# A change to a kernel

A Trainium2 kernel in raw Bass. Each change is traced through the code before it is run; then its result is given, and at the end why.

## The inputs

From the reference program:

~~~python
kernel_name = 'mk_gnn_preln_d4_gnn_r8_d6eeb2'
~~~

The reference program's inputs, by name, type and shape:

~~~text
x: float32 [1250, 512]
src: int32 [21250]
dst: int32 [21250]
edge_attr_128: float32 [21250, 128]
edge_weight: float32 [21250]
edge_weight1: float32 [21250, 1]
L0_gnn_W_self: float32 [512, 512]
L0_gnn_W_neigh: float32 [512, 512]
L0_gnn_bias: float32 [512]
L0_gnn_gamma: float32 [512]
L0_gnn_beta: float32 [512]
L1_gnn_W1: float32 [512, 256]
L1_gnn_b1: float32 [256]
L1_gnn_W2: float32 [256, 512]
L1_gnn_b2: float32 [512]
L2_gnn_W1: float32 [512, 640]
L2_gnn_b1: float32 [512]
L2_gnn_W2: float32 [512, 512]
L2_gnn_b2: float32 [512]
L2_gnn_W_ih: float32 [1536, 512]
L2_gnn_W_hh: float32 [1536, 512]
L2_gnn_b_ih: float32 [1536]
L2_gnn_b_hh: float32 [1536]
L2_gnn_gamma: float32 [512]
L2_gnn_beta: float32 [512]
L2_gnn_run_mean: float32 [512]
L2_gnn_run_var: float32 [512]
L3_gnn_W: float32 [512, 512]
L3_gnn_b: float32 [512]
~~~

## The kernel

This version passes the check below. Parts that the changes do not touch are left out, as marked.

~~~python
from contextlib import ExitStack
import numpy as np
import concourse.bass as bass
from concourse import mybir
F32 = mybir.dt.float32
I32 = mybir.dt.int32
F32R = mybir.dt.float32r
BF16 = mybir.dt.bfloat16
ALU = mybir.AluOpType
ACT = mybir.ActivationFunctionType
AX_X = mybir.AxisListType.X
P = 128
# ... lines 13 to 20 left out
JV = E // P
REST = E - JV * P
COL = 8
J = -(-(JV + 1) // COL) * COL
PAIR = 2 * P
CELLS = NT * NT
CELL_CHUNKS = (E + CELLS * (P - 1)) // P
CELL_CHUNKS = -(-CELL_CHUNKS // 8) * 8
# ... lines 29 to 31 left out
SPARE = 2
SPAN = 512 // (CELLS + 1)
SPANS = -(-J // SPAN)
# ... lines 35 to 43 left out
EARLY = CELL_CHUNKS // TURN // COL
def at_least(eng, semaphore, value):
    if not isinstance(value, int) or value > 0:
        eng.wait_ge(semaphore, value)
def numbered(names):
    return {name: n for n, name in enumerate(names)}
def build_gnn(nc, x_in, src_in, dst_in, attr_in, w_in, w1_in, w_self, w_neigh, b0, gamma0, beta0,
              w1_1, b1_1, w2_1, b2_1, w1_2, b1_2, w2_2, b2_2, w_ih, w_hh, b_ih, b_hh,
              gamma2, beta2, mean2, var2, w_3, b_3, out):
    cell_rows = nc.dram_tensor("cell_rows", (P * (CELL_CHUNKS + SPARE), 4), F32, kind="Internal").ap()
# ... lines 54 to 62 left out
    c_dram = [nc.dram_tensor(f"c{k}", (P, D), F32, kind="Internal").ap() for k in range(3)]
    z_dram = nc.dram_tensor("z", (P, NT * D), F32, kind="Internal").ap()
    ys_dram = nc.dram_tensor("ys", (P, NT * D), F32, kind="Internal").ap()
    adj3_dram = nc.dram_tensor("adj3", (P, AW), F32, kind="Internal").ap()
    w1e_dram = nc.dram_tensor("wt_w1e", (P, D), F32, kind="Internal").ap()
    with ExitStack() as ctx:
        def sb(name, shape, dt=F32):
            return ctx.enter_context(nc.sbuf_tensor(name, shape, dt))
        def sem(name):
            return ctx.enter_context(nc.semaphore(name))
        def sb_under(name, shape, dt):
            with nc.sbuf_tensor(name, shape, dt) as tensor:
                return tensor
        low = sb_under("low", [P, 4 * D + 4 * P], F32R)
        hot_dst = low[:, 4 * D:].rearrange("p (c f) -> p c f", c=4)
        low_part = low[:, 0:4 * D].rearrange("p (c f) -> p c f", c=4)
        parts3 = sb_under("parts3", [P, 2 * NT * D + 4 * NT * P], F32R)
        h3 = parts3[:, 0:2 * NT * D].rearrange("p (a s f) -> p a s f", a=2, s=NT)
        a3 = parts3[:, 2 * NT * D:].rearrange("p (b a s d) -> p b a s d", b=2, a=2, s=NT)
        def sb_behind(words, name, shape, dt):
            with nc.sbuf_tensor(name + "_before", [P, words], F32):
                return sb_under(name, shape, dt)
        gru_low = [sb_behind(low.shape[1] + b * KT * D, f"gru_low{b}", [P, KT, D], F32R) for b in range(6)]
        over_rows = low.shape[1] + 6 * KT * D + 4 * D
        turned_parts = sb_behind(low.shape[1] + 6 * KT * D, "turned_parts", [P, 2, 2, KT, P], F32R)
        agg_low = sb_behind(2 * AW - 8 * D, "agg_low", [P, 2, KT, P], F32R)
        spare_high = sb_behind(over_rows, "spare_high", [P, 9, D], F32R)
        arena = sb("arena", [P, 2 * AW + 3 * NT * D])
        adj = arena[:, 0:2 * AW]
        matrices = arena[:, 0:3 * AW].rearrange("p (m f) -> p m f", m=3)
        nodes = arena[:, 2 * AW:].rearrange("p (a t d) -> p a t d", a=3, t=NT)
        xs = nodes[:, 0]
        h = nodes[:, 1]
        g = arena[:, 2 * AW + 2 * NT * D:]
        ws_high = sb_under("ws_high", [P, 2, KT, D], F32R)
        ws = sb("ws", [P, 2, KT, D])
        high = sb_under("high", [P, 4, D], F32R)
        tiles = sb("tiles", [P, 4, D])
        vec = sb("vec", [P, 3, D])
        free = sb("free", [P, 2 * D + 2 * P])
        cellm = free[:, 0:CELL_CHUNKS * 4].rearrange("p (c w) -> p c w", c=CELL_CHUNKS)
        pay1 = sb("pay1", [P, J, 4])
        idx1 = sb("idx1", [P, J], I32)
        idx2 = sb("idx2", [P, J], I32)
        pay2 = sb("pay2", [P, J, 2])
        ident = sb("ident", [P, P])
        iota1 = sb("iota1", [P, P])
        ones = sb("ones", [P, 1])
        stats = sb("stats", [P, 6])
        mv = sb("mv", [P, NT, 2])
        rstd = sb("rstd", [P, NT])
        one_mv = sb("one_mv", [P, 2])
        one_rstd = sb("one_rstd", [P, 1])
        deg = sb("deg", [P, 2 * NT])
        invc = sb("invc", [P, NT])
        dinv = sb("dinv", [P, NT])
        dmask = sb("dmask", [P, NT])
        tabf = sb("tabf", [P, 4])
# ... lines 121 to 128 stand in the diff
        B1 = CELLS + 1
        B2 = NT + 1
        O_PARTS = [0, 9, 18, 27, SPANS]
        BATCHES = [0, 2, 6, 14, 24, SPANS]
        scur = [0]
        def sort_part(words, dt=F32):
            a = adj[:, scur[0]:scur[0] + words]
            scur[0] += words
            return a if dt is F32 else a.bitcast(dt)
        oh1 = sort_part(B1 * J // 2, BF16).rearrange("p (j b) -> p j b", j=J)
        picked = sort_part(2 * SPAN * B1).rearrange("p (a j b) -> p a j b", a=2, j=SPAN)
        row_of = sort_part(SPANS * P // 2, BF16).rearrange("p (g m) -> p g m", g=SPANS)
        later = sort_part((P + SPANS) // 2 + 1, BF16)
        below = sort_part(P // 2, BF16)
        ones_b = sort_part(P // 2, BF16)
        base_b = sort_part(B1 + 1, BF16)
        base_hi, base_lo = base_b[:, 0:B1], base_b[:, B1 + 1:2 * B1 + 1]
        oh = sort_part(B2 * J // 2, BF16).rearrange("p (b j) -> p b j", b=B2)
        cs = sort_part(B2 * J // 2, BF16).rearrange("p (b j) -> p b j", b=B2)
        sel = sort_part(B2 * J)
        assert scur[0] <= 2 * AW
        xf = xs.rearrange("p t d -> p (t d)")
        cursor = [0]
        def temp(words, dt=F32):
            a = xf[:, cursor[0]:cursor[0] + words]
            cursor[0] += words
            return a if dt is F32 else a.bitcast(dt)
        srci, dsti = temp(J, I32), temp(J, I32)
        t_i = temp(J, I32)
        t_j = temp(J, I32)
        st_f, dt_f = temp(J), temp(J)
        cell_b = temp(J // 2).bitcast(BF16)
        dt_b = temp(J // 2).bitcast(BF16)
        wt_t, w1t_t = temp(J), temp(J)
        sum_a, sum_b = temp(J), temp(J)
        iob = temp(52).bitcast(BF16)
        iob_f = temp(J)
        tri = temp(P)
        onesq = temp(P)
        ptot = temp(B2)
        pcum = temp(B2)
        before = temp(B1)
        base_i = temp(B1, I32)
        base_t = temp(B1, I32)
        cnts = temp(B1)
        cnti = temp(B1, I32)
        nsup = temp(B1)
        endp = temp(B1)
        offs = temp(B1)
        pidx = temp(3)
        cmp_t = temp(B1)
        assert cursor[0] <= NT * D
        assert GROUP * P + GROUP // 2 * 3 * P <= arena.shape[1] - 3 * AW
        spare = arena[:, 3 * AW:]
        ohs = spare[:, 0:GROUP * P].rearrange("p (c s) -> p c s", c=GROUP)
        ohd_a = spare[:, GROUP * P:(GROUP + 12) * P].rearrange("p (c m d) -> p c m d", c=4, m=3)
        ohd_b = tiles[:].rearrange("p b f -> p (b f)")[:, 0:12 * P].rearrange("p (c m d) -> p c m d", c=4, m=3)
        deg_parts = spare[:, 0:2 * NT * P].rearrange("p (m t d) -> p m t d", m=2, t=NT)
# ... lines 187 to 196 left out
        y0 = tiles[:, 2:4]
        hT = tiles[:, 0:2].rearrange("p b (k n) -> p b k n", k=KT)
        g1 = g[:, 0:NT * DH].rearrange("p (t f) -> p t f", t=NT)
        x1 = g[:, NT * DH:2 * NT * DH].rearrange("p (t f) -> p t f", t=NT)
        a1 = tiles[:, 2, :].rearrange("p (b f) -> p b f", b=2)
        a1T = tiles[:, 3, :].rearrange("p (b k n) -> p b k n", b=2, k=2)
        y1 = tiles[:, 0:2]
        w1_front = vec[:, 0].rearrange("p (k f) -> p k f", k=2)
        w1_back = pay1[:].rearrange("p j w -> p (j w)")[:, 0:2 * DH].rearrange("p (k f) -> p k f", k=2)
# ... lines 206 to 214 left out
        rows = adj_part(GROUP * D).rearrange("p (c f) -> p c f", c=GROUP)
        erow = adj_part(GROUP * EW).rearrange("p (c f) -> p c f", c=GROUP)
        erow_far = ws[:, 1].rearrange("p k f -> p (k f)")[:, 0:GROUP * EW].rearrange("p (c f) -> p c f", c=GROUP)
        erowT = adj_part(4 * P).rearrange("p (c f) -> p c f", c=4)
        w1e_sb = adj_part(D)
        def edge_rows(k, n=1):
            bank = erow if k % WIDE < GROUP else erow_far
            return bank[:, k % GROUP:k % GROUP + n]
        def lows(k):
            return k - k // 4
        hot_far = free[:, 2 * D:2 * D + 2 * P].rearrange("p (c f) -> p c f", c=2)
        gates = rows[:, 0:4]
        h2T_high, h2T_low = turned_parts[:, 0], turned_parts[:, 1]
        w1h_high, w1h_low = gru_low[0], gru_low[1]
        hT_high = high[:, 0:2].rearrange("p b (k n) -> p b k n", k=KT)
        acur[0] = 2 * AW - 8 * D
        vec2_start = acur[0]
        vec2 = adj_part(8 * D).rearrange("p (v f) -> p v f", v=8)
        assert acur[0] <= 2 * CELLS * P
        at3 = gru_end + 6 * D
        assert at3 >= parts3.shape[1] and at3 + 2 * NT * P <= vec2_start
        adj_part3 = adj[:, at3:at3 + 2 * NT * P].rearrange("p (b s d) -> p b s d", b=2, s=NT)
        b1_v, bx_v, by_v, bz_v, bw_v, cr_v, cz_v, cn_v = (vec2[:, k] for k in range(8))
        sc_v, sh_v = free[:, 0:D], free[:, D:2 * D]
        mean_v = vec[:, 2]
        var_v = tiles[:, 0]
        one_more = vec[:, 0]
        ering_high = sb_under("ering_high", [P, 2, D], F32R)
        ering = sb("ering", [P, COL, EW])
        assert over_rows + 9 * D <= vec2_start and low.shape[1] == (KT + 1) * D
        gru_high = [[ws_high[:, 0, k] for k in range(KT)],
                    [spare_high[:, 2 + k] for k in range(KT)],
                    [spare_high[:, n] for n in (0, 1, 6, 7)],
                    [ws_high[:, 1, k] for k in range(KT)],
                    [low[:, k * D:(k + 1) * D] for k in range(KT)],
                    [low[:, KT * D:(KT + 1) * D], spare_high[:, 8], ering_high[:, 0], ering_high[:, 1]]]
        loaded = sem("loaded")
        ends_loaded = sem("ends_loaded")
        edges_loaded = sem("edges_loaded")
        iota_ready = sem("iota_ready")
        sort_const = sem("sort_const")
        hot1_ready = sem("hot1_ready")
        weights_copied = sem("weights_copied")
        base_ready = sem("base_ready")
        raw_loaded = [sem(f"raw_loaded{k}") for k in range(2)]
        wt_stored = [sem(f"wt_stored{k}") for k in range(2)]
        vec_loaded = sem("vec_loaded")
        const_ready = sem("const_ready")
        zero_ready = sem("zero_ready")
        zeroed = sem("zeroed")
        cells_zeroed = sem("cells_zeroed")
        step = sem("step")
        totals_ready = sem("totals_ready")
        order_ready = [sem(f"order_ready{k}") for k in range(2)]
        sorted_all = sem("sorted_all")
        vec_folded = sem("vec_folded")
        x1_ready = sem("x1_ready")
        square_ready, root_ready = sem("square_ready"), sem("root_ready")
        sums_clear = sem("sums_clear")
# ... lines 274 to 281 stand in the diff
        e_scattered = [sem(f"e_scattered{k}") for k in range(COL)]
        x_free = sem("x_free")
        src_distance, src_hot = sem("src_distance"), sem("src_hot")
        dst_hot, weighted = sem("dst_hot"), sem("weighted")
        block_done, block_added = sem("block_done"), sem("block_added")
        adj3_stored = [sem(f"adj3_stored{k}") for k in range(4)]
        adj3_loaded = [sem(f"adj3_loaded{k}") for k in range(2)]
        deg_ready, dinv_ready = sem("deg_ready"), sem("dinv_ready")
        w2_loaded, m_stored = sem("w2_loaded"), sem("m_stored")
        b2_loaded, b2_ready = sem("b2_loaded"), sem("b2_ready")
        xe_loaded = [sem(f"xe_loaded{k}") for k in range(NT)]
        he_ready = sem("he_ready")
        he_stored = [sem(f"he_stored{k}") for k in range(4)]
        ye_stored = [sem(f"ye_stored{k}") for k in range(2)]
        z_loaded = [sem(f"z_loaded{k}") for k in range(2)]
        norm_ready = sem("norm_ready")
        ys_loaded = [sem(f"ys_loaded{k}") for k in range(2)]
        y_used = sem("y_used")
        high3, low3 = sem("high3"), sem("low3")
        p_loaded, w3_loaded = sem("p_loaded"), sem("w3_loaded")
        h_ready = sem("h_ready")
        w_loaded, w2_there = sem("w_loaded"), sem("w2_there")
        p_stored = [sem(f"p_stored{k}") for k in range(2)]
        g_ready = sem("g_ready")
        rows_passed = sem("rows_passed")
        g_landed = [sem(f"g_landed{k}") for k in range(GROUP)]
        erow_landed = [sem(f"erow_landed{k}") for k in range(WIDE // 4)]
        turned, turned_read = sem("turned"), sem("turned_read")
        hot_distance = sem("hot_distance")
        edge_mm, msg_added, high_ready, msg_ready = sem("edge_mm"), sem("msg_added"), sem("high_ready"), sem("msg_ready")
        hot_ready, summed, sums_added = sem("hot_ready"), sem("summed"), sem("sums_added")
        gru_loaded = sem("gru_loaded")
        weight_high, weight_low = sem("weight_high"), sem("weight_low")
        p_high, p_low = sem("p_high"), sem("p_low")
        w3_high, w3_low, agg_low_ready = sem("w3_high"), sem("w3_low"), sem("agg_low_ready")
        part_turned, part_high, part_low = sem("part_turned"), sem("part_high"), sem("part_low")
        b1_loaded = sem("b1_loaded")
        w1e_loaded = sem("w1e_loaded")
        vec2_loaded = sem("vec2_loaded")
        gate_in, gate_out = sem("gate_in"), sem("gate_out")
        x_done = sem("x_done")
        stored = sem("stored")
        blocks = [("w1h", 0), ("hh0", 0), ("hh1", 1), ("hh2", 2), ("w3", 0), ("ih0", 0), ("ih1", 1), ("ih2", 2),
                  ("neigh", 0), ("self", 0)]
        PREFIX2_AFTER = 5
        DINV_AFTER = 1
        BN_AFTER = 4
        BEHIND = 3
        act_jobs = []
        for n, (name, third) in enumerate(blocks):
            act_jobs += [("w", n, k) for k in range(5 if n == 0 else KT)]
            if name[0:2] == "ih":
                act_jobs += [("m", third, k) for k in range(KT)] + [("c", third)]
        for t in range(NT + 1):
            act_jobs += ([("hsT", t)] if t < NT else []) + ([("zs", t - 1)] if t else [])
        h1_jobs = ["deg0", "deg1", ("h1T", 0)]
        for t in range(NT):
            h1_jobs += ([("h1T", t + 1)] if t + 1 < NT else []) + [("g1", t)]
# ... lines 340 to 343 left out
        dve_jobs = ["before", "total"] + [("slot", g) for g in range(SPANS)] + ["prefix2", "tables"] + [("ys", t) for t in range(NT)]
# ... lines 345 to 373 left out
        def e_bank(k):
            return pb[(2, 3, 6, 7)[k % 4]]
        block = ctx.enter_context(nc.Block())
        def store_weights(sp, n):
            sp.wait_ge(act_read, wj[n])
            if n == 0:
                sp.dma_start(w1e_dram, tiles[:, 0]).then_inc(wt_stored[0], 16)
            sp.dma_start(wt_dram[blocks[n][0]], ws[:, n % 2].rearrange("p k f -> p (k f)")).then_inc(wt_stored[n % 2], 16)
        @block.sync
        def _(sp):
            def column(dst, src1d, done):
                sp.dma_start(dst[:, 0:JV], src1d[0:JV * P].rearrange("(p j) -> p j", j=JV)).then_inc(done, 16)
                sp.dma_start(dst[0:REST, JV:JV + 1], src1d[JV * P:E].rearrange("(p j) -> p j", j=1)).then_inc(done, 16)
            sp.wait_ge(const_ready, 1)
            column(srci, src_in, ends_loaded)
            column(dsti, dst_in, ends_loaded)
            column(wt_t, w_in, edges_loaded)
            column(w1t_t, w1_in.rearrange("e a -> (e a)"), edges_loaded)
            sp.wait_ge(zero_ready, 1)
            zc = (CELL_CHUNKS + SPARE) * 4
            sp.dma_start(cell_rows.rearrange("(p c) w -> p (c w)", p=P), h.rearrange("p t d -> p (t d)")[:, 0:zc]).then_inc(cells_zeroed, 16)
            for k in range(KT):
                sp.dma_start(b2_col[:, k:k + 1], b2_2[k * P:(k + 1) * P].rearrange("(p a) -> p a", a=1)).then_inc(b2_loaded, 16)
            zd = (DST_CHUNKS + SPARE) * EW
            part = zd // 6
            dz = dst_rows.rearrange("(p c) w -> p (c w)", p=P)
            for k in range(6):
                sp.dma_start(dz[:, k * part:(k + 1) * part], h.rearrange("p t d -> p (t d)")[:, 0:part]).then_inc(zeroed, 16)
            for n, (name, third) in enumerate(blocks):
                if n >= 2:
                    sp.wait_ge(for_act, wj[n - 2])
                wide = DE + D if name == "w1h" else D
                raw = raw_src[name]
                sp.dma_start(wst[:, n % 2, :, 0:wide],
                             raw[third * D:(third + 1) * D, :].rearrange("(o p) f -> p o f", p=P)).then_inc(raw_loaded[n % 2], 16)
                if n == 3:
                    sp.wait_ge(zeroed, 16 * 6)
                    sp.dma_start(w2_raw, w2_2.rearrange("(o p) f -> p o f", p=P)).then_inc(w2_loaded, 16)
                if 1 <= n <= len(stored_blocks):
                    store_weights(sp, n - 1)
                if n == len(blocks) - 1:
                    sp.wait_ge(b2_ready, 1)
                    for k, v in enumerate((b0, gamma0, beta0)):
                        sp.dma_start(vec[:, k], v.rearrange("(a f) -> a f", a=1).to_broadcast([P, D])).then_inc(vec_loaded, 16)
                    sp.wait_ge(sorted_all, 1)
                    sp.wait_ge(x_free, 1)
                    for t in range(NT):
                        m = P if t + 1 < NT else LAST
                        sp.dma_start(xs[0:m, t], x_in[t * P:t * P + m, :]).then_inc(xe_loaded[t], 16)
                if blocks[n - 2][0][0:2] == "ih":
                    gate = blocks[n - 2][1]
                    sp.wait_ge(act_read, A[("c", gate)] + 1)
                    sp.dma_start(wt_dram[f"m{gate}"], m_out.rearrange("p k f -> p (k f)")).then_inc(m_stored, 16)
                    sp.dma_start(c_dram[gate], c_out).then_inc(m_stored, 16)
            for t in range(1, NT + 2):
                if t <= NT:
                    sp.wait_ge(act_read, A[("zs", t - 1)] + 1)
                    sp.dma_start(z_dram[:, (t - 1) * D:t * D], he[:, (t - 1) % 4]).then_inc(he_stored[(t - 1) % 4], 16)
# ... lines 432 to 441 stand in the diff
            for q in range(2):
                sp.dma_start(ering[:, 4 * q:4 * q + 4, 0:DE], edge_v[:, 4 * q:4 * q + 4, :]).then_inc(e_loaded[q], 16)
            sp.wait_ge(for_dve, V[("ys", NT - 1)] + 1)
            for k in range(4):
                sp.wait_ge(he_stored[k], 16 * ((NT + 3 - k) // 4))
            sp.dma_start(ws[:].rearrange("p b k f -> p (b k f)"), z_dram[:, 0:2 * KT * D]).then_inc(z_loaded[0], 16)
            sp.wait_ge(dve_read, V[("ys", NT - 1)] + 1)
            w1_parts = w1_1.rearrange("(k p) f -> p k f", p=P)
            sp.dma_start(w1_front, w1_parts[:, 0:2]).then_inc(w_loaded, 16)
            sp.dma_start(w1_back, w1_parts[:, 2:4]).then_inc(w_loaded, 16)
            turns = J // COL
            def edge_turn(i, last):
                for q in range(2):
                    for k in range(4 * q, 4 * q + 4):
                        sp.wait_ge(e_scattered[k], 16 * i)
                    if not last or q == 0:
                        sp.dma_start(ering[:, 4 * q:4 * q + 4, 0:DE],
                                     edge_v[:, bass.ds(COL * i + 4 * q, 4), :]).then_inc(e_loaded[q], 16)
                    else:
                        k = JV - COL * i
                        sp.dma_start(ering[:, 4:k, 0:DE], edge_v[:, COL * i + 4:JV, :]).then_inc(e_loaded[q], 16)
                        sp.dma_start(ering[0:REST, k, 0:DE], attr_in[JV * P:E, :]).then_inc(e_loaded[q], 16)
            for i in range(1, EARLY):
                edge_turn(i, False)
            sp.wait_ge(block_added, CELL_CHUNKS)
            edges3 = [0, NT * D, (NT + 2 * KT) * D, 2 * NT * D, AW]
            def store3(k):
                part3 = slice(edges3[k], edges3[k + 1])
                sp.dma_start(adj3_dram[:, part3], matrices[:, 2, part3]).then_inc(adj3_stored[k], 16)
            store3(2)
            store3(0)
            sp.wait_ge(adj3_stored[2], 16)
            sp.dma_start(hf[:, 2 * KT * D:], z_dram[:, 2 * KT * D:]).then_inc(z_loaded[1], 16)
            store3(3)
            store3(1)
            for k in range(2):
                sp.wait_ge(ye_stored[k], 16 * (NT // 2))
            sp.wait_ge(adj3_stored[0], 16)
            for t in range(NT - 1):
                sp.dma_start(xs[:, t], x_in[t * P:(t + 1) * P, :]).then_inc(xe_loaded[t], 16)
            edge_turn(EARLY, False)
            sp.wait_ge(x_free, 2)
            sp.dma_start(xs[0:LAST, NT - 1], x_in[(NT - 1) * P:N, :]).then_inc(xe_loaded[NT - 1], 16)
            with sp.Fori(EARLY + 1, turns - 1) as i:
                edge_turn(i, False)
            edge_turn(turns - 1, True)
            sp.wait_ge(wt_stored[0], 16 * 4)
            sp.wait_ge(wt_stored[1], 16 * 2)
            sp.wait_ge(m_stored, 16 * 6)
            sp.wait_ge(for_dve, V[("a1", NT - 1)] + 1)
            sp.dma_start(b1_v, b1_2.rearrange("(a f) -> a f", a=1).to_broadcast([P, D])).then_inc(b1_loaded, 16)
            for v, row in ((bx_v, b_ih[0:D]), (by_v, b_ih[D:2 * D]), (bz_v, b_ih[2 * D:3 * D]),
                           (bw_v, b_hh[2 * D:3 * D]), (sc_v, gamma2), (sh_v, beta2)):
                sp.dma_start(v, row.rearrange("(a f) -> a f", a=1).to_broadcast([P, D])).then_inc(vec2_loaded, 16)
            sp.dma_start(mean_v, mean2.rearrange("(a f) -> a f", a=1).to_broadcast([P, D])).then_inc(vec2_loaded, 16)
            for v, k in ((cr_v, 0), (cz_v, 1), (cn_v, 2)):
                sp.dma_start(v, c_dram[k]).then_inc(vec2_loaded, 16)
            sp.dma_start(w1e_sb, w1e_dram).then_inc(w1e_loaded, 16)
# ... lines 500 to 504 left out
            def rows_turn(i, n=WIDE, between=None):
                for q in range(n // 4):
                    at_least(sp, turned, WIDE * i + 4 * q - 12)
                    sp.sem_inc(rows_passed, 1)
                    at_least(sp, msg_added, WIDE * i + 4 * q - 12)
                    sp.sem_inc(rows_passed, 1)
                    at_least(sp, hot_ready, WIDE * i + 4 * q - 12)
                    sp.sem_inc(rows_passed, 1)
                    sp.dma_start(edge_rows(4 * q, 4), edge_t[:, bass.ds(WIDE * i + 4 * q, 4), :]).then_inc(erow_landed[q], 16)
                    if between:
                        between(q)
            for t in range(NT):
                if t == NT // 2:
                    for k in range(COL):
                        sp.wait_ge(e_scattered[k], 16 * turns)
                    rows_turn(0)
                sp.wait_ge(dve_read, V[("p2", t)] + 1)
                sp.dma_start(p_rows[t * P:(t + 1) * P, :], tiles[:, 2 + t % 2]).then_inc(p_stored[t % 2], 16)
            gru_flat = gru_w.rearrange("p b k f -> p (b k f)")
            def gru_piece(n):
                c = bass.ds(GRU_PIECE * n, GRU_PIECE)
                sp.dma_start(gru_flat[:, c], gru_dram[:, c]).then_inc(gru_loaded, 16)
            whole = DST_CHUNKS // WIDE
            first_pieces = GRU_PIECES - 4 * (whole - 1)
            for n in range(first_pieces):
                gru_piece(n)
            with sp.Fori(1, whole) as i:
                rows_turn(i, WIDE, lambda q: gru_piece(4 * i + q + (first_pieces - 4)))
            rows_turn(whole, DST_CHUNKS % WIDE)
            sp.wait_ge(vec_folded, 1)
            sp.dma_start(vec[:, 2], b_3.rearrange("(a f) -> a f", a=1).to_broadcast([P, D])).then_inc(vec_loaded, 16)
            sp.wait_ge(for_dve, V[("hn", NT - 1)] + 1)
            def load_adj3(t):
                sp.dma_start(adj_part3[:, t % 2], adj3_dram.rearrange("p (t s d) -> p t s d", t=NT, s=NT)[:, t]
                             ).then_inc(adj3_loaded[t % 2], 16)
            load_adj3(0)
            load_adj3(1)
            sp.dma_start(ws[:, 0].rearrange("p k f -> p (k f)"), wt_dram["w3"]).then_inc(w3_loaded, 16)
            for t in range(2, NT):
                sp.wait_ge(low3, PARTS3[("matrix", t - 2)] + 1)
                load_adj3(t)
            for t in range(NT):
                n = P if t + 1 < NT else LAST
                sp.wait_ge(x_done, t + 1)
                sp.dma_start(out[t * P:t * P + n, :], xs[0:n, t]).then_inc(stored, 16)
            sp.wait_ge(stored, 16 * NT)
        @block.gpsimd
        def _(pool):
            def passed():
                pool.sem_inc(pool_passed, 1)
            nc.gpsimd.memset(srci, 0)
            nc.gpsimd.memset(dsti, NT * P)
            nc.gpsimd.memset(wt_t, 0.0)
            nc.gpsimd.memset(w1t_t, 0.0).then_inc(const_ready, 1)
            nc.gpsimd.iota(iob_f, [[1, J]], base=0, channel_multiplier=0,
                           allow_small_or_imprecise_dtypes=True)
            nc.gpsimd.iota(pidx, [[P, 3]], base=0, channel_multiplier=1,
                           allow_small_or_imprecise_dtypes=True).then_inc(iota_ready, 1)
            nc.gpsimd.memset(ident[:], 1.0).then_inc(const_ready, 1)
            nc.gpsimd.memset(tri, 1.0).then_inc(const_ready, 1)
            pool.wait_ge(const_ready, 3)
            nc.gpsimd.affine_select(out=ident[:], in_=ident[:], compare_op=ALU.is_equal, fill=0.0, base=0,
                                    pattern=[[1, P]], channel_multiplier=-1).then_inc(const_ready, 1)
            nc.gpsimd.affine_select(out=tri, in_=tri, compare_op=ALU.is_gt, fill=0.0, base=0,
                                    pattern=[[1, P]], channel_multiplier=-1).then_inc(const_ready, 1)
            nc.gpsimd.iota(iota1[:], [[1, P]], base=1, channel_multiplier=0,
                           allow_small_or_imprecise_dtypes=True).then_inc(const_ready, 1)
            nc.gpsimd.memset(onesq, 1.0).then_inc(const_ready, 1)
            nc.gpsimd.memset(ones[:], 1.0).then_inc(const_ready, 1)
            pool.wait_ge(cells_zeroed, 16)
# ... lines 575 to 608 stand in the diff
            turns = J // COL
            nc.gpsimd.memset(ering[:, :, DE + 2:EW], 0.0).then_inc(e_ready, 1)
            def prepare_edges(i, q):
                for k in range(4 * q, 4 * q + 4):
                    at_least(pool, e_scattered[k], 16 * i)
                passed()
                c = bass.ds(COL * i + 4 * q, 4)
                nc.gpsimd.tensor_copy(ering[:, 4 * q:4 * q + 4, DE:DE + 2], pay2[:, c, :]).then_inc(e_ready, 1)
                nc.gpsimd.tensor_copy(gidx[:, 4 * q:4 * q + 4], idx2[:, c]).then_inc(edges_indexed, 1)
            def edges_there(i, q, last=False):
                pool.wait_ge(e_loaded[q], 16 * i + (32 if last and q else 16))
                passed()
                pool.wait_ge(e_ready, 2 * i + q + 2)
                passed()
                pool.wait_ge(edges_indexed, 2 * i + q + 1)
                passed()
            def scatter_column(k):
                nc.gpsimd.indirect_dma_start(dst_rows[:, :], bass.IndirectOffsetOnAxis(gidx[:, k:k + 1], 0),
                                             ering[:, k, :], None).then_inc(e_scattered[k], 16)
            def weights_turn(i, with_column=None):
                for q in range(TURN // 2):
                    pool.wait_ge(dst_hot, TURN * i + 2 * q + 2)
                    hot = ohd(2 * q, 2)
                    nc.gpsimd.tensor_tensor(hot[:, :, 1:3], hot[:, :, 0:1].to_broadcast([P, 2, 2, P]),
                                            cellm[:, bass.ds(TURN * i + 2 * q, 2), 2:4].unsqueeze(3).to_broadcast([P, 2, 2, P]),
                                            ALU.mult).then_inc(weighted, 1)
                    if q == 1 and with_column is not None:
                        scatter_column(with_column)
            def weights_and_edges(i):
                for k in range(COL):
                    if k % 4 == 0:
                        prepare_edges(i, k // 4)
                        edges_there(i, k // 4)
                    weights_turn(COL * i + k, k)
            pool.wait_ge(cells_loaded, 16)
            for i in range(EARLY):
                weights_and_edges(i)
            for i in range(COL * EARLY, CELL_CHUNKS // TURN):
                weights_turn(i)
            def scatter_edges(i, q, last=False):
                prepare_edges(i, q)
                edges_there(i, q, last)
                for k in range(4 * q, 4 * q + 4):
                    scatter_column(k)
            with pool.Fori(EARLY, turns - 1) as i:
                scatter_edges(i, 0)
                scatter_edges(i, 1)
            scatter_edges(turns - 1, 0)
            scatter_edges(turns - 1, 1, True)
            pool.wait_ge(h_ready, 2 * NT)
            nc.gpsimd.memset(g, 0.0).then_inc(sums_clear, 1)
            for k in range(2):
                pool.wait_ge(p_stored[k], 16 * (NT // 2))
            def gather_turn(i, n=WIDE):
                for k in range(n):
                    if k % 4 == 0:
                        pool.wait_ge(erow_landed[k // 4], 16 * i + 16)
                        passed()
                    if k % 2 == 0:
                        at_least(pool, summed, WIDE * i + k - 6)
                        passed()
                    nc.gpsimd.indirect_dma_start(rows[:, k % GROUP, :], None, p_rows[:, :],
                                                 bass.IndirectOffsetOnAxis(edge_rows(k).bitcast(I32)[:, 0, DE:DE + 1], 0)
                                                 ).then_inc(g_landed[k % GROUP], 16)
            gather_turn(0)
            with pool.Fori(1, DST_CHUNKS // WIDE) as i:
# ... lines 675 to 677 left out
        def _(act):
# ... lines 679 to 686 left out
            nc.scalar.copy(pay1[:, :, 2], wt_t)
            nc.scalar.copy(pay1[:, :, 3], w1t_t).then_inc(weights_copied, 1)
            for n in range(len(blocks)):
# ... lines 690 to 699 left out
                if n == 0:
                    copy_job(("w", 0, 4), tiles[:, 0])
# ... lines 702 to 710 left out
            def one_hot_sources():
                def turn(i):
                    for q in range(TURN // 2):
                        at_least(act, block_done, TURN * i + 2 * q - 6)
                        for k in (2 * q, 2 * q + 1):
                            ins = nc.scalar.activation(ohs[:, k], iota1[:], ACT.Abs,
                                                       bias=cellm[:, bass.ds(TURN * i + k, 1), 0:1].rearrange("p a w -> p (a w)"))
# ... lines 718 to 722 left out
                with act.Fori(1, CELL_CHUNKS // TURN) as i:
# ... lines 724 to 811 left out
            def turned_copy(c, k):
                act.wait_ge(turned, c + 1)
                at_least(act, edge_mm, c - 3)
                nc.scalar.copy(erowT[:, k % 4], pb[k % 2][:, 0:P]).then_inc(turned_read, 1)
            def relu(c, k):
                act.wait_ge(msg_added, c + 1)
                at_least(act, summed, c - 3)
                row = rows[:, k % GROUP]
                nc.scalar.activation(row if k % 4 == WHOLE else high[:, k % 4], row, ACT.Relu).then_inc(high_ready, 1)
            def hot(c, k):
                act.wait_ge(turned, c + 1)
                nc.scalar.activation(hot_far[:, k % 2], iota1[:], ACT.Abs, bias=edge_rows(k)[:, 0, DE + 1:DE + 2]).then_inc(hot_distance, 1)
                at_least(act, summed, c - 3)
# ... lines 825 to 830 left out
            def turn(i, n, last):
                for k in range(n):
                    c = WIDE * i + k
                    if not last or k + 4 < n:
                        turned_copy(c + 4, k + 4)
                    if not last or k + 1 < n:
# ... lines 837 to 839 left out
            with act.Fori(1, DST_CHUNKS // WIDE) as i:
# ... lines 841 to 901 left out
        def _(pe):
            def to_act(job):
                at_least(pe, act_read, A[job] - 3)
                return act_bank(job)
            def to_dve(job):
                at_least(pe, dve_read, V[job] - 3)
# ... lines 908 to 918 left out
            def linear(job, parts, wide):
                b, done = (to_dve(job), for_dve) if job in V else (to_act(job), for_act)
                n = sum(x.shape[1] for x, _ in parts)
# ... lines 922 to 935 left out
            def columns(g):
                return min(SPAN, J - SPAN * g)
            def hot_span(g, n):
                return oh1[:, SPAN * g:SPAN * g + n].rearrange("p j b -> p (j b)")
            def count_span(g):
                n = columns(g) * B1
                for job, left in (("before", later[:, SPANS - 1 - g:SPANS - 1 - g + P]), ("total", ones_b)):
                    ins = nc.tensor.matmul(dve_bank(job)[:, 0:n], left, hot_span(g, columns(g)), start=g == 0, stop=g == SPANS - 1)
                    if g == SPANS - 1:
# ... lines 945 to 962 left out
            for n in range(len(blocks)):
                if n <= len(stored_blocks):
                    for g in range(4 * n, 4 * n + 4 if n < len(stored_blocks) else SPANS):
# ... lines 966 to 988 left out
            def build_blocks():
                def turn(i):
                    for k in range(TURN):
                        at_least(pe, block_added, TURN * i + k - 3)
# ... lines 993 to 998 left out
                with pe.Fori(1, CELL_CHUNKS // TURN) as i:
# ... lines 1000 to 1096 left out
            def t_edges(i, k):
                c = WIDE * i + k
                pe.wait_ge(erow_landed[k // 4], 16 * i + 16)
                at_least(pe, turned_read, c - 1)
                nc.tensor.transpose(pb[k % 2][:, 0:P], edge_rows(k)[:, 0, 0:DE], ident[:]).then_inc(turned, 1)
            def m_edges(i, k):
                c = WIDE * i + k
                pe.wait_ge(turned_read, c + 1)
                at_least(pe, msg_added, c - 3)
                nc.tensor.matmul(e_bank(k)[:], erowT[:, k % 4], w1e_sb, start=True, stop=True).then_inc(edge_mm, 1)
            def s_edges(i, k):
# ... lines 1108 to 1114 left out
                if k % 2 == 0:
                    at_least(pe, sums_added, WIDE // 2 * i + k // 2 - 1)
# ... lines 1117 to 1126 left out
            def turn(i, n, first, last):
                for k in range(n):
                    if not last or k + 4 < n:
                        t_edges(i + (k + 4) // WIDE, (k + 4) % WIDE)
                    if not last or k + 3 < n:
                        m_edges(i + (k + 3) // WIDE, (k + 3) % WIDE)
                    if not (first and k == 0):
# ... lines 1134 to 1136 left out
            with pe.Fori(1, turns) as i:
# ... lines 1138 to 1155 left out
            def three_products(t, job, parts, b, first, last):
                bank = to_dve((job, t)) if first else dve_bank((job, t))
                for k in range(KT):
# ... lines 1159 to 1161 left out
                    nc.tensor.matmul(bank[:], parts[0][:, k], high_w, start=first and k == 0, stop=False)
                    nc.tensor.matmul(bank[:], parts[0][:, k], low_w, start=False, stop=False)
                    ins = nc.tensor.matmul(bank[:], parts[1][:, k], high_w, start=False, stop=last and k == KT - 1)
                if last:
# ... lines 1166 to 1178 left out
            def sum_rows3(t, rows_of, first, last):
                b = to_dve(("agg3", t)) if first else dve_bank(("agg3", t))
                pe.wait_ge(low3, PARTS3[("matrix", t)] + 1)
                for k in rows_of:
                    if t == 0:
                        pe.wait_ge(low3, PARTS3[("row", k)] + 1)
                    for left, right in ((0, 0), (0, 1), (1, 0)):
                        ins = nc.tensor.matmul(b[:], a3[:, t % 2, left, k], h3[:, right, k],
                                               start=first and k == rows_of[0] and left + right == 0,
                                               stop=last and k == rows_of[-1] and left == 1)
                if last:
# ... lines 1190 to 1192 left out
            def turn3(t):
                pe.wait_ge(dve_read, V[("agg3", t)] + 1)
                turn_tile(("agg3T", t), tiles[:, 2 + t % 2])
# ... lines 1196 to 1210 left out
        def _(dve):
# ... lines 1212 to 1225 left out
            vts(later[:, 0:SPANS + P], iob_f[:, 0:SPANS + P], float(SPANS), None, ALU.is_ge)
# ... lines 1227 to 1233 left out
            for q in range(len(O_PARTS) - 1):
                c = slice(SPAN * O_PARTS[q], min(SPAN * O_PARTS[q + 1], J))
# ... lines 1236 to 1238 left out
            vts(row_of, iob_f[:, 0:SPANS].unsqueeze(2).to_broadcast([P, SPANS, P]), pidx[:, 0:1], None, ALU.is_equal)
# ... lines 1240 to 1244 left out
            vts(pay1[:, :, 0], st_f, 1.0, -1.0, ALU.add, ALU.mult)
            link(vts(pay1[:, :, 1], dt_f, 1.0, None, ALU.add))
            def whole(b):
                return b[:, 0:SPAN * B1].rearrange("p (j b) -> p b j", j=SPAN)
            dve.wait_ge(for_dve, V["before"] + 1)
            nc.vector.tensor_reduce(before, whole(dve_bank("before")), AX_X, ALU.add).then_inc(dve_read, 1)
# ... lines 1251 to 1266 left out
            for n in range(len(BATCHES) - 1):
                c = slice(SPAN * BATCHES[n], min(SPAN * BATCHES[n + 1], J))
                for span in range(BATCHES[n], BATCHES[n + 1]):
                    k = min(SPAN, J - SPAN * span)
                    dve.wait_ge(for_dve, V[("slot", span)] + 1)
                    vtt(picked[:, span % 2, 0:k], dve_bank(("slot", span))[:, 0:k * B1].rearrange("p (j b) -> p j b", j=k),
                        oh1[:, SPAN * span:SPAN * span + k], ALU.mult).then_inc(dve_read, 1)
                    dve.wait_ge(dve_read, V[("slot", span)] + 1)
                    link(nc.vector.tensor_reduce(sum_a[:, SPAN * span:SPAN * span + k], picked[:, span % 2, 0:k], AX_X, ALU.add))
# ... lines 1276 to 1281 left out
                nc.vector.tensor_copy(idx1[:, c], sum_a[:, c]).then_inc(order_ready[0], 1)
# ... lines 1283 to 1288 left out
            nc.vector.tensor_copy(pay2[:].bitcast(I32)[:, :, 0], srci)
            link(vts(pay2[:, :, 1], dt_f, 1.0, -1.0, ALU.add, ALU.mult))
            def places(buckets, bucket_of, chunks, unit, job, idx, tab_cols, width, ready):
                ohb, csb = oh[:, 0:buckets], cs[:, 0:buckets]
                link(vtt(ohb, iob[:, 0:buckets].unsqueeze(2).to_broadcast([P, buckets, J]),
                         bucket_of.unsqueeze(1).to_broadcast([P, buckets, J]), ALU.is_equal))
# ... lines 1295 to 1297 left out
                link(nc.vector.tensor_copy(pcum[:, 0:buckets], csb[:, :, J - 1]))
# ... lines 1299 to 1318 left out
                for lo in range(0, J, width):
# ... lines 1320 to 1335 left out
            places(B2, dt_b, DST_CHUNKS, PAIR, "prefix2", idx2, [3], J, order_ready[1])
# ... lines 1337 to 1389 left out
            def hot(i, k):
                vtt(ohd(k % TURN, 1)[:, :, 0], counting.unsqueeze(1),
                    cellm[:, bass.ds(2 * TURN * i + k, 1), 1:2].to_broadcast([P, 1, P]), ALU.is_equal).then_inc(dst_hot, 1)
            def table_values(table, last):
                _, values = nc.values_load_multi_w_load_instructions(
                    table, engines=[mybir.EngineType.DVE], min_val=0, max_val=last,
                    skip_runtime_bounds_check_because="the table's entries are counts, cut to the last place by a minimum")
                return values
            def add_block(i, k, at):
                n = 2 * TURN * i + k
                dve.wait_ge(block_done, n + 1)
                at_least(dve, block_added, n)
                cell = matrices[:, :, bass.ds(at, P)]
                vtt(cell, pb[k % 4][:, 0:3 * P].rearrange("p (m d) -> p m d", m=3), cell, ALU.add).then_inc(block_added, 1)
            def turn(i, last):
                at = table_values(cell_at[0:1, bass.ds(2 * TURN * i, 2 * TURN)], (CELLS - 1) * P)
                for k in range(2 * TURN):
                    add_block(i, k, at[k])
                    if not last or k < TURN:
# ... lines 1409 to 1417 left out
            with dve.Fori(1, turns - 1) as i:
# ... lines 1419 to 1505 left out
            for t in range(NT):
# ... lines 1507 to 1510 left out
                read(("p2", t), lambda b: vtt(tiles[:, 2 + t % 2], b[:], b1_v, ALU.add))
# ... lines 1512 to 1535 left out
            def add_sums(i, q):
                n = WIDE // 2 * i + q
                at = table_values(dst_at[0:1, bass.ds(n, 1)], (NT - 1) * D)[0]
                dve.wait_ge(summed, 2 * n + 2)
                at_least(dve, sums_added, n)
                tile = g[:, bass.ds(at, D)]
                vtt(tile, pb[4 + q % 2][:], tile, ALU.add).then_inc(sums_added, 1)
            def turn(i, n, first, last):
                pairs = WIDE // 2
                for k in range(n):
                    if not last or k + 2 < n:
                        message(i + (k + 2) // WIDE, (k + 2) % WIDE)
                    if not last or k + 1 < n:
                        low(i + (k + 1) // WIDE, (k + 1) % WIDE)
                    if k % 2 == 1 and not (first and k == 1):
                        add_sums(i if k > 1 else i - 1, (k // 2 - 1) % pairs)
                if last:
# ... lines 1553 to 1558 left out
            with dve.Fori(1, turns) as i:
# ... lines 1560 to 1580 left out
            for t in range(NT):
                r, z, n, m = (gates[:, k] for k in range(4))
                count = deg[:, t:t + 1]
                rest = xs[:, t]
                def without_gates():
                    link(vtt(m, h[:, t], one_more, ALU.mult))
                    link(vtt(rest, rest, m, ALU.add))
                    link(vtt(rest, rest, sh_v, ALU.add))
# ... lines 1589 to 1614 left out
                link(vtt(rest, rest, n, ALU.add))
# ... lines 1616 to 1622 left out
            def sum3(t):
                if t >= 2:
                    dve.wait_ge(for_act, A[("agg3T", t - 2)] + 1)
                read(("agg3", t), lambda b: nc.vector.tensor_copy(tiles[:, 2 + t % 2], b[:]))
# ... lines 1627 to 1666 left out
~~~

## The check

Each version is built for the chip and then run in the instruction-level simulator with its race detector on. The run must end, and the outputs must be finite and agree with the reference within bounds. A version can fail by a data race, a semaphore race, a deadlock, NaN or inf, wrong values, a read of memory that it has not written, or a refusal by the build. The simulator fills memory that was never written with NaN and refuses most reads of bytes that still belong to an earlier tile.

## Change 1, to the kernel above

~~~diff
--- before.py
+++ after.py
@@ -121,8 +121,7 @@
         places_at = sb("places_at", [1, CELL_CHUNKS + DST_PAIRS], I32)
         cell_at = places_at[:, 0:CELL_CHUNKS]
         dst_at = places_at[:, CELL_CHUNKS:]
-        gidx = sb("gidx", [P, 2 * SPAN], I32)
-        cring = tiles[:, 3, 0:2 * SPAN * 4].rearrange("p (a c w) -> p a c w", a=2, c=SPAN)
+        gidx = sb("gidx", [P, COL], I32)
         pb = [ctx.enter_context(nc.psum_tensor(f"pb{n}", [P, 512], F32)) for n in range(8)]
         adj3 = adj.rearrange("p (m c d) -> p m c d", m=2, c=CELLS)
         wst = g[:, 0:2 * KT * 640].rearrange("p (b k f) -> p b k f", b=2, k=KT)
@@ -274,8 +273,8 @@
         for_act, act_read = sem("for_act"), sem("act_read")
         for_dve, dve_read = sem("for_dve"), sem("dve_read")
         pool_passed = sem("pool_passed")
-        c_scattered = [[sem(f"c_scattered{a}_{k}") for k in range(SPAN)] for a in range(2)]
-        cells_indexed, edges_indexed = sem("cells_indexed"), sem("edges_indexed")
+        c_scattered = [sem(f"c_scattered{k}") for k in range(SPAN)]
+        edges_indexed = sem("edges_indexed")
         cells_loaded = sem("cells_loaded")
         e_loaded = [sem(f"e_loaded{k}") for k in range(2)]
         e_ready = sem("e_ready")
@@ -432,10 +431,8 @@
                 if t >= 2:
                     sp.wait_ge(dve_read, V[("ys", t - 2)] + 1)
                     sp.dma_start(ys_dram[:, (t - 2) * D:(t - 1) * D], ye[:, t % 2]).then_inc(ye_stored[t % 2], 16)
-            for a in range(2):
-                for k in range(SPAN):
-                    full = a == 0 or k < J - SPAN * (SPANS - 1)
-                    sp.wait_ge(c_scattered[a][k], 16 * (SPANS // 2 - (not full)))
+            for k in range(SPAN):
+                sp.wait_ge(c_scattered[k], 16 * (SPANS if k < J - SPAN * (SPANS - 1) else SPANS - 1))
             sp.dma_start(free[:, 0:CELL_CHUNKS * 4],
                          cell_rows.rearrange("(p c) w -> p (c w)", p=P)[:, 0:CELL_CHUNKS * 4]).then_inc(cells_loaded, 16)
             edge_v = attr_in[0:JV * P, :].rearrange("(p j) f -> p j f", j=JV)
@@ -575,34 +572,18 @@
             passed()
             pool.wait_ge(weights_copied, 1)
             passed()
-            def index_span(i, a, n=SPAN):
-                for k in range(n):
-                    at_least(pool, c_scattered[a][k], 16 * i)
-                passed()
-                c = bass.ds(SPAN * (2 * i + a), n)
-                nc.gpsimd.tensor_copy(cring[:, a, 0:n], pay1[:, c, :])
-                nc.gpsimd.tensor_copy(gidx[:, SPAN * a:SPAN * a + n], idx1[:, c]).then_inc(cells_indexed, 1)
-            def scatter_span(i, a, prepare_next, n=SPAN):
-                pool.wait_ge(cells_indexed, 2 * i + a + 1)
-                passed()
-                for k in range(n):
-                    nc.gpsimd.indirect_dma_start(cell_rows[:, :], bass.IndirectOffsetOnAxis(gidx[:, SPAN * a + k:SPAN * a + k + 1], 0),
-                                                 cring[:, a, k], None).then_inc(c_scattered[a][k], 16)
-                if prepare_next:
-                    prepare_next()
-            rest = J - SPAN * (SPANS - 1)
+            def scatter_span(span):
+                if span >= 2:
+                    pool.wait_ge(c_scattered[SPAN - 1], 16 * (span - 1))
+                for k in range(min(SPAN, J - SPAN * span)):
+                    j = SPAN * span + k
+                    nc.gpsimd.indirect_dma_start(cell_rows[:, :], bass.IndirectOffsetOnAxis(idx1[:, j:j + 1], 0),
+                                                 pay1[:, j], None).then_inc(c_scattered[k], 16)
             for n in range(len(BATCHES) - 1):
-                first, last = BATCHES[n] // 2, BATCHES[n + 1] // 2 - 1
-                final = n == len(BATCHES) - 2
                 pool.wait_ge(order_ready[0], n + 1)
                 passed()
-                index_span(first, 0)
-                if last > first:
-                    with pool.Fori(first, last) as i:
-                        scatter_span(i, 0, lambda: index_span(i, 1))
-                        scatter_span(i, 1, lambda: index_span(i + 1, 0))
-                scatter_span(last, 0, lambda: index_span(last, 1, rest if final else SPAN))
-                scatter_span(last, 1, None, rest if final else SPAN)
+                for span in range(BATCHES[n], BATCHES[n + 1]):
+                    scatter_span(span)
             pool.wait_ge(order_ready[1], 1)
             passed()
             pool.wait_ge(zeroed, 16 * 6)
~~~

### Trace

1. The diff, in order.
 - `gidx` shrinks from `[P, 2 * SPAN]` to `[P, COL]` int32. `cring`, a view in `tiles[:, 3]`, goes away.
 - `c_scattered` goes from two sets of SPAN semaphores to one set. `cells_indexed` goes away and `edges_indexed` stays.
 - SP's wait before the load of `cell_rows` into `free` becomes one total per `c_scattered[k]`.
 - On Pool, `index_span`, the two-slot `scatter_span` and the `Fori` go. The new unrolled `scatter_span(span)` scatters from `pay1[:, j]` with offsets `idx1[:, j:j + 1]`, and throttles on `c_scattered[SPAN - 1]`.

2. `gidx` with COL = 8. The remaining users are `gidx[:, 4 * q:4 * q + 4]` for q = 0, 1, and `gidx[:, k:k + 1]` for k = 0..7. The highest column is 7, so the width suffices. The edge stage writes it under `edges_indexed` before `edges_there` waits for `2 * i + q + 1`, so its first read follows its write. No SBUF is added.

3. Removed names. `cring`, `cells_indexed`, `index_span` and Pool's `rest` have no printed use outside the removed block. SP's own `REST` is a different name. The block took these waits with it: `at_least(pool, c_scattered[a][k], 16 * i)` for every column of a slot before reuse, and `cells_indexed` between copy and scatter. The second protected the copies in `cring` and `gidx`, which no longer exist here. The first also kept each semaphore to one DMA in flight; step 7 returns to that.

4. Operands of the new scatter. `pay1[:, j]` is `[P, 4]` F32 with a contiguous last dimension, against `cell_rows` of width 4; the old source `cring[:, a, k]` had the same shape. `idx1[:, j:j + 1]` is `[P, 1]` I32, the shape of the old offset. Pool is the engine the Trainium skill's DMA page names for indirect DMA. These operands close.

5. Are `pay1` and `idx1` written before they are read? DVE writes `pay1[:, :, 0]` and `[:, :, 1]`, the latter inside `link`, ahead of the batches on its queue. ACT writes columns 2 and 3 with `weights_copied`, for which Pool waits. DVE writes `idx1[:, c]` with `.then_inc(order_ready[0], 1)` for c = SPAN * BATCHES[n] onward, and Pool waits `order_ready[0]` >= n + 1. The first batch covers spans 0 and 1, the second 2..5, the fourth 14..23, the last 24..SPANS - 1. `for span in range(BATCHES[n], BATCHES[n + 1])` reads exactly those columns, and `min(SPAN, J - SPAN * span)` cuts the last span at J. The reads are covered.

6. Are they overwritten while a scatter still reads? The DMA now reads `pay1` itself, so its life lasts to the scatter's completion. The printed overwrite is `w1_back`, loaded by SP after its c_scattered waits in program order. Those waits ask 16 * SPANS for k below `J - SPAN * (SPANS - 1)`, and 16 * (SPANS - 1) for the rest. Column k is scattered in every span when k is inside the short last span, otherwise in all but the last. The totals equal every increment ever given, so SP passes only when all scatters have landed. `free` is loaded from `cell_rows` after that, and `w1_back` later. No data race appears from the printed lines.

7. The throttle: `if span >= 2: pool.wait_ge(c_scattered[SPAN - 1], 16 * (span - 1))`. Running it:
 - Span 0: no wait; one scatter on `c_scattered[SPAN - 1]`, total to come 16.
 - Span 1: no wait; a second scatter on the same semaphore, total to come 32.
 - Span 2: the wait asks 16 while both DMAs may be in flight.
 - Span 10: the wait asks 144, while spans 0..9 have been issued and 160 is to come.
 - Last span: the wait asks 16 * (SPANS - 2), with 16 * (SPANS - 1) to come.
 The value is always reachable, since all the required increments have been issued. There is no deadlock.

8. Which increments meet the span 2 wait? Intended are the 16 of span 0. Is span 0's scatter ordered before span 1's? Between them Pool issues other scatters with no completion wait. The Trainium skill's DMA page says nothing orders DMAs across the 16 engines, and that two DMAs in flight sharing one semaphore let a wait pass before the earlier has fully landed, because the later one's engine completions fill the count. It asks for one semaphore per in-flight slot, not one per stream. Here value 16 can be made of span 0's increments, of span 1's, or of a mixture. Is there another edge from span 0's completion to span 1's issue? For span 1 none is printed: batch 0 holds both spans behind the single `order_ready[0]` >= 1, and DVE does not wait for scatters in the printed lines. The ambiguity stands.

9. Did the old code have it? Slot a's semaphore k was waited to 16 * i by `index_span` before the i-th reuse, and the other slot had its own set. Each wait met the complete total issued so far, so no other increment could fill it. The two sets kept two spans in flight without ambiguity; the merge into one set drops that.

10. Does the ambiguity harm data? The throttle protects no buffer: every `pay1` and `idx1` column is separate and remains intact. The wait for other columns k < SPAN - 1 is absent too, but their only waiter is SP with full totals. So values would come out right; the fault is the ordering of the semaphore itself. Shared semaphores elsewhere with several DMAs in flight, such as `zeroed` at `16 * 6`, are waited for at the full total, a different case from this partial one.

11. Weighing. Data ordering, operands, totals and progress close. What remains is a partial wait on `c_scattered[SPAN - 1]` with two unordered DMAs outstanding, first at span 2 and repeated in later spans. It does not depend on input values, and a detector that asks which increments can meet a wait should report it there. The forecast is a semaphore race; the doubt is whether the simulator treats scatters from one Pool queue as completing in order.

Verdict before the run: it fails with a semaphore race (chance of passing: 17 in 100).

### Result

The version failed with a semaphore race.

~~~text
SemaphoreRace: Pool (I-593) waits for semaphore $136 c_scattered4 >= 16, which can be met by Pool (I-573) (incremented it to 16) and also by Pool (I-588) (incremented it to 32): on hardware the wait may pass after either.
~~~

## Trying a fix

Steps 7 and 8 found it. `c_scattered4` is `c_scattered[SPAN - 1]`; I-593 is span 2's wait for 16, I-573 span 0's scatter, I-588 span 1's. Waiting on each column's own semaphore for `16 * span` before reusing it leaves one scatter outstanding per semaphore.

~~~diff
--- before.py
+++ after.py
@@ -574,8 +574,8 @@
             passed()
             def scatter_span(span):
-                if span >= 2:
-                    pool.wait_ge(c_scattered[SPAN - 1], 16 * (span - 1))
                 for k in range(min(SPAN, J - SPAN * span)):
                     j = SPAN * span + k
+                    at_least(pool, c_scattered[k], 16 * span)
+                    passed()
                     nc.gpsimd.indirect_dma_start(cell_rows[:, :], bass.IndirectOffsetOnAxis(idx1[:, j:j + 1], 0),
                                                  pay1[:, j], None).then_inc(c_scattered[k], 16)
~~~

Before span s reuses `c_scattered[k]`, exactly 16 * s has been issued on it, so the wait counts every earlier increment and the next comes after it. The waits are reachable and SP's totals are unchanged. `pay1` and `idx1` still feed the scatters directly. The added `passed()` calls only raise `pool_passed`, for which no printed line waits. The remaining risk is a data fault that the semaphore race hid, such as a left-out overwrite of `pay1` or `idx1`. Chance of passing: 86 in 100.

The patched version passed the check.

The run confirms that a wait for `16 * span` before each reuse of `c_scattered[k]` removes the race, with right outputs; the patched version was not run on a chip. It cures the fault. At most SPAN scatters are now outstanding, so a span no longer overlaps the whole of the one before. The waits for k below SPAN - 1 and the `passed()` calls were not tested alone.

## Why change 1 failed

The deciding rule is that, on a semaphore that DMAs increment, a DMA's increment which a wait does not count is safe only when it is ordered after the wait or after the increments that the wait counted. Span 1's increment is ordered after neither. The Trainium skill's DMA page asks for one semaphore per in-flight slot. Before the change, each slot had its own set, waited for at its full total before reuse.

On a chip the wait could pass early, but it guards no buffer: `pay1` and `idx1` columns are distinct, and SP waits for full totals before loading `free`. No printed data would be harmed; whether looser throttling strains the descriptor ring is not run.

The trace in hindsight. The forecast was right. Steps 7 and 8 decided it, and they hold. Step 9 rightly named what protected the original. Step 11's doubt, whether the simulator treats scatters of one Pool queue as completing in order, is settled: it does not for this wait. The patched version passed with the scatters still reading `pay1` and `idx1` directly, which bears out steps 5 and 6.

To carry over. When a change merges per-slot DMA semaphores or drops a staging ring, check at each remaining wait whether its value is the full total issued on that semaphore so far; a partial total is a semaphore race where an increment that the wait does not count is ordered neither after the wait nor after the increments that it counts, even where no buffer depends on it.
